# A change to a kernel

A Trainium2 kernel in raw Bass. Each change is traced through the code before it is run; then its result is given, and at the end why.

## The inputs

From the reference program:

~~~python
kernel_name = 'mk_seq_postln_d1_jaxref_r8_41af75'
~~~

The reference program's inputs, by name, type and shape:

~~~text
L0_attn_hidden_states: float32 [8, 512, 128]
L0_attn_W_in: float32 [512, 128]
L0_attn_conv_w: float32 [256, 4]
L0_attn_conv_b: float32 [256]
L0_attn_log_dt: float32 [256]
L0_attn_log_A_real: float32 [256, 8]
L0_attn_A_imag: float32 [256, 8]
L0_attn_C_re: float32 [256, 8]
L0_attn_C_im: float32 [256, 8]
L0_attn_D: float32 [256]
L0_attn_W_out: float32 [128, 256]
L0_ffn_gate_w: float32 [8, 128]
L0_ffn_gate_b: float32 [8]
L0_ffn_expert_bias: float32 [8]
L0_ffn_w1: float32 [8, 128, 512]
L0_ffn_b1: float32 [8, 512]
L0_ffn_w2: float32 [8, 512, 128]
L0_ffn_b2: float32 [8, 128]
~~~

## The kernel

This version passes the check below. Parts that the changes do not touch are left out, as marked.

~~~python
import math
from contextlib import ExitStack
import numpy as np
import concourse.bass as bass
from concourse import mybir
F32 = mybir.dt.float32
I32 = mybir.dt.int32
U32 = mybir.dt.uint32
ALU = mybir.AluOpType
ACT = mybir.ActivationFunctionType
AX = mybir.AxisListType
P = 128
BATCH, SEQ, DM = 8, 512, 128
CHAN, STATES, TAPS = 256, 8, 4
EXPERTS, DFF = 8, 512
TOKENS = BATCH * SEQ
CHUNK = P
CHUNKS = SEQ // CHUNK
TILES = TOKENS // P
PAIRS = TILES // 2
GH = 8
STRIPS, STRIP = 4, 32
PAIR = GH // STRIPS
GROUPS = CHAN // GH
LAGS = CHUNKS - 1
SCOLS = LAGS * BATCH
KLEN = CHUNK + 1
KROW = 2 * CHUNK
BLOCKS = TILES + EXPERTS - 1
REGION = TOKENS + P
EMPTY_ROW = EXPERTS // 2 * REGION
SLOT_ROWS = EMPTY_ROW + P
FILL_ROWS = 7
FILL_TURNS = SLOT_ROWS // P // FILL_ROWS
FILLS = (5, 5, 5, 4)
KINDS = EXPERTS + 1
MANY = 1000.0
EARLY_QUADS = 5
EARLY_BLOCKS = 12
assert EARLY_BLOCKS <= 4 * EARLY_QUADS - (EXPERTS - 1) and EARLY_BLOCKS % 4 == 0
QUADS = TILES // 4
SHORT_PAUSE, PAUSED_STORES = 128, 24
ROW = DM + 4
TOKEN_COL = DM
NO_TOKEN = 1 << 17
FCH = DFF // P
EPS = 1e-5
MAGIC = float(1.5 * 2 ** 23)
TWO_PI = 6.2831850
QUARTER = float(math.pi / 2)
TURN = float(1.0 / (2.0 * math.pi))
T_SLOTS = 8
LAG_ORDER = (3, 1, 2)
X_BANKS, Z_BANKS = (4, 5, 0, 1), (2, 3, 6, 7)
LEAD = 3
WARMING = 3
A_BATCH = 4
XPAD = TAPS - 1
FIRST = 2 * GH
EARLY = 14
UP_BANKS, SLOT_BANKS, DOWN_BANKS = (0, 1, 4, 5), (2, 3), (6, 7)
AHEAD = 2
HT_LEAD, F1_LEAD = 3, 2
ROWS_RING, OUT_RING, STAGE_RING, DEEP = 12, 12, 4, 4
X1_RING = 8
assert EARLY_BLOCKS == ROWS_RING and BLOCKS == 3 * ROWS_RING + 3
def wait_past(engine, semaphore, count):
    if not isinstance(count, int) or count > 0:
        engine.wait_ge(semaphore, count)
def wait_apart(engine, semaphore, count):
    if not isinstance(count, int) or count > 0:
        engine.wait_ge(semaphore, count)
        engine.nop(nofuse=True)
def build(nc, hidden_t, w_in_t, conv_w, conv_b, states, d_skip, w_out, gate_w_t,
          gate_b, expert_bias, w1, b1, w2, b2, out):
    kext = nc.dram_tensor("kernel_rows", [CHAN, KROW], F32).ap()
    rows_dram = nc.dram_tensor("decay_and_turns", [2, P * GROUPS], F32).ap()
    toeplitz = bass.AP(kext.tensor, 0, [[1, P], [KROW, CHAN], [1, CHUNK]])
    slots_dram = nc.dram_tensor("dispatched_rows", [SLOT_ROWS, ROW], F32).ap()
    out_rows = out.rearrange("b l d -> (b l) d")
    ctx = ExitStack()
    with ctx:
        def sb(name, shape, dt=F32):
            return ctx.enter_context(nc.sbuf_tensor(name, shape, dt))
        def sem(name):
            return ctx.enter_context(nc.semaphore(name))
        banks = ctx.enter_context(nc.psum_tensor("banks", [P, 8 * 512], F32))
        bank = [banks[:, i * 512:(i + 1) * 512] for i in range(8)]
        def backwards(i, at, count):
            return bass.AP(banks[:, :].tensor, i * 512 + at, [[8 * 512, P], [CHUNK, count], [-1, CHUNK]])
        X = sb("X", [P, CHAN, TILES])
        Z = sb("Z", [P, CHAN, TILES])
        BR = sb("BR", [P, 3 * 4096])
        CR = sb("CR", [P, GROUPS * KLEN])
        TR = sb("TR", [P, T_SLOTS * GH * CHUNK])
        RE = sb("RE", [P, 4096 + 3840])
        RW, EN = RE[:, 0:4096], RE[:, 4096:]
# ... lines 98 to 106 left out
        XT = sb("XT", [P, A_BATCH, XPAD + SEQ])
# ... lines 108 to 110 left out
        BC = Wx[:, :, :].rearrange("p t c -> p (t c)").rearrange("p (k m c) -> p k m c", k=2, m=4)
        V = Win[:, 0:2 * GH * SCOLS].rearrange("p (k h c) -> p k h c", k=2, h=GH)
# ... lines 113 to 128 left out
        LATE = 2048 + 384
        before = Win[:, 2 * GH * SCOLS:]
        ones = EN[:, 2048:2176]
        w_out_d = cbias[:, :]
        centre = sb("centre", [P, DM + EXPERTS])
        Wo = Wx[:, :, :].rearrange("p t c -> p (t c)")[:, 0:2 * (DM + EXPERTS)].rearrange("p (j c) -> p j c", j=2)
        gwT = sb("gwT", [P, EXPERTS])
        gbias = sb("gbias", [P, 3, EXPERTS])
        XG = EN[:, 2816:3328].rearrange("p (k h t) -> p k h t", k=2, h=GH)
        YT = EN[:, 3328:3840].rearrange("p (k c) -> p k c", k=2)
        GT = RW[:, 0:2048].rearrange("p (s k c) -> p s k c", s=2, k=4)
# ... lines 140 to 148 left out
        LG = EN[:, 3712:3744].rearrange("p (k e) -> p k e", k=4)
        first = EN[:, 3744:3776].rearrange("p (k e) -> p k e", k=4)
        top = EN[:, 3776:3784].rearrange("p (i k) -> p i k", i=2)
        def late(at, shape, dt=F32):
            view = CR[:, LATE + 768 + at:LATE + 768 + at + shape]
            return view if dt == F32 else view.bitcast(dt)
        pos = late(216, 4 * X1_RING, U32).rearrange("p (s k) -> p s k", s=X1_RING)
        posf = late(44, 4)
# ... lines 157 to 168 left out
        OH = EN[:, 0:80].rearrange("p (s e k) -> p s e k", s=2, e=EXPERTS)
# ... lines 170 to 179 left out
        XS = rows_home[:, 0:ROWS_RING * ROW].rearrange("p (s c) -> p s c", s=ROWS_RING)
        F = rows_home[:, 2048:2048 + OUT_RING * DM].rearrange("p (s c) -> p s c", s=OUT_RING)
        stage_home = Z[:, :, :].rearrange("p t c -> p (t c)")
        WS = stage_home[:, 0:STAGE_RING * DFF].rearrange("p (s c) -> p s c", s=STAGE_RING)
        HT = stage_home[:, 2048:2048 + DEEP * DFF].rearrange("p (s c) -> p s c", s=DEEP)
# ... lines 185 to 195 left out
        s_late = sem("late_weights_loaded")
        s_xt = [sem(f"batch_loaded{k}") for k in range(A_BATCH)]
        s_pad = sem("padding_zeroed")
        s_wo = sem("output_weights_loaded")
# ... lines 200 to 202 left out
        s_wop = sem("output_weights_extended")
        s_wox = sem("output_weights_copied")
        s_one = sem("ones_ready")
        s_warm = sem("warming_zeros_ready")
# ... lines 207 to 256 left out
        s_tp = sem("gated_transposed")
        s_gt = sem("gated_t_copied")
        s_o = sem("mixer_projected")
        s_sq = sem("squares_summed")
# ... lines 261 to 299 left out
        LOG_DT, LOG_A, A_IM, C_RE, C_IM = range(5)
        (DT, EA, AR, AI, TURNS, TH, EM1, ER, CM1, WR, WI, T1, T2, PP, QQ, AXX, AYY, MX, RAT, PHI, AMP, DEN, T3,
         T4) = range(24)
        def block_of(step, behind):
            n = step - behind
            return n if 0 <= n < BLOCKS else None
        def table_values(engine, which, n, last):
            return nc.values_load_multi_w_load_instructions(
                which[0:1, n:n + 4] if isinstance(n, int) else which[0:1, bass.ds(n, 4)], engines=[engine.engine], min_val=0, max_val=last,
                skip_runtime_bounds_check_because="the table is counted on the chip and clamped to its range")[1]
        def projected(slot, k):
            at = (k % 2) * (DM + EXPERTS)
            return bank[2 + slot * 2 + k // 2][:, at:at + DM + EXPERTS]
        def all_projected(slot, first_col, cols):
            pair = banks[:, (2 + slot * 2) * 512:(4 + slot * 2) * 512].rearrange("p (b c) -> p b c", b=2)
            return pair[:, :, 0:2 * (DM + EXPERTS)].rearrange("p b (k c) -> p b k c", k=2)[:, :, :, first_col:first_col + cols]
        def quad_of(step, behind):
            n = step - behind
            if not 0 <= n < QUADS:
                return None
            return n, n % 2, (n + A_BATCH) % BATCH
        def stage_weights(queue, n, e):
            wait_past(queue, s_up, n - (STAGE_RING - 1))
            queue.dma_start(WS[:, n % STAGE_RING, :], w1.rearrange("e d f -> (e d) f")[bass.ds(e * P, P), :])\
                 .then_inc(s_ws[n % STAGE_RING], 16)
        def load_batch(queue, b):
            slot = b % A_BATCH
            queue.dma_start(XT[:, slot, XPAD:], hidden_t[:, b, :]).then_inc(s_xt[slot], 16)
        block = ctx.enter_context(nc.Block(no_gpsimd_drain=True))
        @block.sync
        def _(sp):
            sp.dma_start(prm[:, :, :], states).then_inc(s_params, 16)
            sp.dma_start(cw_row[:, :], conv_w.rearrange("t c -> (t c)").unsqueeze(0)).then_inc(s_cw, 16)
            for b in range(2, A_BATCH):
                load_batch(sp, b)
            sp.dma_start(cbias[:, :], conv_b.to_broadcast([P, CHAN])).then_inc(s_cb, 16)
# ... lines 336 to 350 left out
            filled = 0
            for b in range(A_BATCH, BATCH):
                turns = FILLS[b - A_BATCH]
                sp.wait_ge(s_a, (b - A_BATCH) * 2 + 2)
                load_batch(sp, b)
                sp.dma_start(rows_of[:, filled:filled + turns, :],
# ... lines 357 to 362 left out
            def load_toeplitz(r, k):
                group = r * T_SLOTS + k
                if not isinstance(r, int):
                    sp.wait_ge(s_tm, group - (T_SLOTS - 1))
                sp.dma_start(Tring[:, k, :, :], toeplitz[:, bass.ds(group * GH, GH), :]).then_inc(s_t[k], 16)
# ... lines 368 to 377 left out
            sp.dma_start(B2.rearrange("p e d -> p (e d)"), b2.to_broadcast([P, EXPERTS * DM])).then_inc(s_ew, 16)
            for n in range(QUADS - A_BATCH):
                sp.wait_ge(s_o, n * 4 + 4)
                load_batch(sp, n)
            last_row = EMPTY_ROW
            def load_slots(n, row):
                slot, turn = n % ROWS_RING, n // ROWS_RING
                if turn:
                    old = n - ROWS_RING
                    sp.wait_ge(s_out[old % OUT_RING], (old // OUT_RING + 1) * 16)
                sp.dma_start(XS[:, slot, :], slots_dram[bass.ds(row, P), :]).then_inc(s_xs[slot], 16)
# ... lines 389 to 393 left out
            rows = table_values(sp, first_row, 0, last_row)
            sp.wait_ge(s_tp, QUADS * 4)
            for n in range(EARLY_QUADS):
                sp.wait_ge(s_sc[(n + A_BATCH) % BATCH], 64)
            for n in range(4):
                load_slots(n, rows[n])
            for g in range(4, BLOCKS, 4):
                if g == EARLY_BLOCKS:
                    sp.wait_ge(s_be2, 2)
                    sp.wait_ge(s_first, 2)
                    for n in range(EARLY_QUADS, QUADS):
                        sp.wait_ge(s_sc[(n + A_BATCH) % BATCH], 64)
                rows = table_values(sp, first_row, g, last_row)
                experts = table_values(sp, bexp, g, EXPERTS - 1)
# ... lines 408 to 413 left out
        def _(pool):
            nc.gpsimd.memset(XT[:, :, 0:XPAD], 0.0).then_inc(s_pad, 1)
            nc.gpsimd.iota(jrow[:, :], [[1, KLEN]], base=0, channel_multiplier=0, allow_small_or_imprecise_dtypes=True)
            nc.gpsimd.iota(tau[:, :], [[CHUNK, LAGS]], base=CHUNK - 1, channel_multiplier=-1,
                           allow_small_or_imprecise_dtypes=True)\
              .then_inc(s_pad, 1)
            nc.gpsimd.memset(YT[:, 1, 64:], 0.0).then_inc(s_yt0, 1)
# ... lines 421 to 440 left out
            def group_tables(r, k):
                g = r * 2 + k
                wait_apart(pool, s_s, g - 1)
                one = bass.ds(g, 1)
                falls = decay.rearrange("p m (s n g) -> p (m s) n g", s=STRIPS, g=GROUPS)[:, :, :, one].rearrange("p m n g -> p m (n g)")
                nc.gpsimd.tensor_tensor(
                    BC[:, k, 0:LAGS, :].rearrange("p m (s r n) -> p (m s) r n", s=STRIPS, r=2),
                    Btab[:, :, :, :, :, one].rearrange("p m s r n g -> p (m s) r (n g)"),
                    falls.unsqueeze(2).to_broadcast([P, LAGS * STRIPS, 2, PAIR * STATES]), ALU.mult).then_inc(s_bc, 1)
            pool.wait_ge(s_c, 2)
            nc.gpsimd.memset(ones, 1.0)
            nc.gpsimd.iota(erow, [[-1, EXPERTS]], base=EXPERTS, channel_multiplier=0, allow_small_or_imprecise_dtypes=True)
            def up_or_down(view, first_up, step_up, first_down, step_down):
                pairs = view.rearrange("p (q r) -> p r q", r=2)
                for r, at, step in ((0, first_up, step_up), (1, first_down, step_down)):
                    nc.gpsimd.iota(pairs[:, r, :], [[step, EXPERTS // 2]], base=at, channel_multiplier=0,
                                   allow_small_or_imprecise_dtypes=True)
            up_or_down(ebase, 0, REGION, 1 - REGION, -REGION)
            up_or_down(free_row, 0, REGION, 1 - REGION, -REGION)
# ... lines 460 to 464 left out
            for r, step in ((0, P), (1, -P)):
                nc.gpsimd.iota(row_steps[:, :, 0:EXPERTS].rearrange("p b (q r) -> p r b q", r=2)[:, r, :, :],
                               [[step, BLOCKS + 1], [0, EXPERTS // 2]], base=0, channel_multiplier=0,
                               allow_small_or_imprecise_dtypes=True)
            nc.gpsimd.iota(brow, [[1, BLOCKS + 1]], base=0, channel_multiplier=0, allow_small_or_imprecise_dtypes=True)
            pool.wait_ge(s_a, PAIRS)
            pool.wait_ge(s_bs, LAGS * 2)
# ... lines 472 to 478 left out
            def apart(columns):
                pauses[0] += 1
                nc.gpsimd.memset(pause[:, 0:columns], 0.0).then_inc(s_pause, 1)
                pool.wait_ge(s_pause, pauses[0])
            def quad_ready(n):
                wait_apart(pool, s_pos, n + 1)
                wait_apart(pool, s_x1, n + 1)
            def dispatch(n, k):
                batch = (n + A_BATCH) % BATCH
                pool.indirect_dma_start(slots_dram, bass.IndirectOffsetOnAxis(pos[:, batch, k:k + 1], 0),
                                        X1[:, batch, k, :], None).then_inc(s_sc[batch], 16)
            def store(n):
                slot = n % OUT_RING
                wait_apart(pool, s_f7, n + 1)
                if n < PAUSED_STORES:
                    apart(SHORT_PAUSE)
                pool.indirect_dma_start(
                    out_rows, bass.IndirectOffsetOnAxis(XS[:, n % ROWS_RING, TOKEN_COL:TOKEN_COL + 1].bitcast(U32), 0),
                    F[:, slot, :], None, bounds_check=TOKENS - 1, oob_is_err=False).then_inc(s_out[slot], 16)
            nc.gpsimd.memset(before, 0.0).then_inc(s_cconst, 1)
            pool.wait_ge(s_cconst, 1)
# ... lines 500 to 517 left out
            pool.indirect_dma_start(slots_dram, bass.IndirectOffsetOnAxis(empty_at, 0), empty_block, None)\
                .then_inc(s_empties, 16)
            for n in range(QUADS):
                quad_ready(n)
                for k in range(4):
# ... lines 523 to 527 left out
        def _(act):
# ... lines 529 to 538 left out
            def c_decay(groups):
                for g in groups:
                    last = nc.scalar.activation(Ctab[:, g, :], jrow[:, :], ACT.Exp, scale=sm[:, AR, g:g + 1])
                last.then_inc(s_ce, 1)
# ... lines 543 to 547 left out
            def keep_z(i, k):
                n = i * 4 + k
                if n == PAIRS - 1:
                    act.wait_ge(s_zlast, 1)
                else:
                    act.wait_ge(s_a, n + 1)
                nc.scalar.activation(z_groups[:, k % 2, :, :, i * 2 + k // 2, :],
                                     bank[Z_BANKS[k]][:, :].rearrange("p (j g c) -> p j g c", j=2, c=GH), ACT.Copy)\
                  .then_inc(s_z, 1)
            def state_sines(i):
                for q, scale, bias in ((1, TWO_PI, 0.0), (0, -TWO_PI, quarter[:, :])):
                    rows = Btab[:, LAG_ORDER[i] - 1, :, q, :, :].rearrange("p s n g -> p s (n g)")
                    if i == 0:
                        act.wait_ge(s_bt, 2)
                    elif q:
                        act.wait_ge(s_bw, i * 6 + 6)
                        nc.scalar.activation(Btab[:, LAG_ORDER[i] - 1, :, 0, :, :].rearrange("p s n g -> p s (n g)"), rows, ACT.Abs)\
                          .then_inc(s_ba, 1)
                    else:
                        act.wait_ge(s_ba, i)
                    nc.scalar.activation(rows, rows, ACT.Sin, scale=scale, bias=bias).then_inc(s_bs, 1)
            def state_decay(lag):
                nc.scalar.activation(decay[:, lag, :], decay_row, ACT.Exp, scale=tau[:, lag:lag + 1]).then_inc(s_be, 1)
            def c_sines(half):
                part = turnsC[:, half * 16:half * 16 + 16, :].rearrange("p g j -> p (g j)")
                act.wait_ge(s_ct, half + 1)
                nc.scalar.activation(part, part, ACT.Sin, scale=TWO_PI).then_inc(s_cs, 1)
            def c_turns(half):
                act.wait_ge(s_phi, 1)
                for g in range(half * 16, half * 16 + 16):
                    last = nc.scalar.activation(turnsC[:, g, :], jrow[:, :], ACT.Identity, scale=sm[:, TURNS, g:g + 1],
                                                bias=sm[:, PHI, g:g + 1])
                last.then_inc(s_cl, 1)
# ... lines 581 to 611 left out
            def group_input(r, k):
                g = r * 2 + k
                wait_past(act, s_s, g - 1)
                nc.scalar.activation(XG[:, k, :, :], X[:, bass.ds(g * GH, GH), :], ACT.Silu).then_inc(s_xg, 1)
            def group_product(r, k):
                g = r * 2 + k
                wait_past(act, s_y, g)
                nc.scalar.activation(BC[:, k, LAGS, :], Ctab[:, bass.ds(g, 1), 1:KLEN].rearrange("p g j -> p (g j)"),
                                     ACT.Copy).then_inc(s_cc, 1)
                act.wait_ge(s_tm, g + 1)
                later_first = backwards(k, CHUNK - 1, 2)
                nc.scalar.activation(YT[:, k, :].rearrange("p (j u) -> p j u", j=2), later_first, ACT.Copy).then_inc(s_yt, 1)
            act.wait_ge(s_xfirst, 1)
# ... lines 625 to 630 left out
            def gate_silu(r):
                part = Z[:, bass.ds(r * 2 * GH, 2 * GH), :].rearrange("p c t -> p (c t)")
                nc.scalar.activation(part, part, ACT.Silu).then_inc(s_zs, 1)
            def groups_and_gate(r):
                for k in range(2):
                    group_product(r, k)
                    group_input(r + 1, k)
                gate_silu(r + 1)
# ... lines 639 to 644 left out
            def copy_gated(s):
                at = quad_of(s, 0)
                if at:
                    n, slot, batch = at
                    wait_past(act, s_o, n * 4 - 4)
                    for j in range(2 if n else 1):
                        act.wait_ge(s_tp, n * 4 + (j * 2 + 2))
                        nc.scalar.activation(GT[:, slot, j * 2:j * 2 + 2, :].rearrange("p k c -> p (k c)"), bank[j],
                                             ACT.Copy).then_inc(s_gt, 1)
            def squares(s):
                at = quad_of(s, 1)
                if at:
                    n, slot, batch = at
                    wait_past(act, s_rs, n - 1)
                    for k in range(4):
                        act.wait_ge(s_o, n * 4 + (k // 2 * 2 + 2))
                        wait_past(act, s_sq, n * 4 + k)
                        nc.scalar.activation(square, projected(slot, k)[:, 0:DM], ACT.Square,
                                             accum_out=ssq[:, slot, k:k + 1]).then_inc(s_sq, 1)
            def deviation(s):
                at = quad_of(s, 1)
                if at:
                    n, slot, batch = at
                    act.wait_ge(s_sq, n * 4 + 4)
                    act.wait_ge(s_sqrt, 1)
                    nc.scalar.activation(sd[:, slot, :], ssq[:, slot, :], ACT.Sqrt, scale=1.0 / DM, bias=epscol[:, :])\
                      .then_inc(s_sd, 1)
            nc.scalar.activation(sd[:, 0, 0:1], epscol[:, :], ACT.Sqrt).then_inc(s_sqrt, 1)
            for s in range(QUADS + 1):
                if s != 1:
                    copy_gated(s)
# ... lines 676 to 679 left out
            def copy_slots(t, j):
                n = t * DEEP + j
                act.wait_ge(s_ep, n + 1)
                wait_past(act, s_up, n - (DEEP - 1))
                nc.scalar.activation(XsT[:, j % DEEP, :], bank[SLOT_BANKS[j % 2]][:, 0:P], ACT.Copy).then_inc(s_ext, 1)
            def expert_deviations(t, j, part):
                act.wait_ge(s_f4, t * DEEP + (j + 1))
                nc.scalar.activation(esd[:, part], emv[:, part, 1], ACT.Sqrt, bias=epscol[:, :]).then_inc(s_f5, 1)
            def bias_and_relu(t, j, experts):
                n = t * DEEP + j
                act.wait_ge(s_up, n + 1)
                wait_past(act, s_dn, n - (DEEP - 1))
                for c in range(FCH):
                    last = nc.scalar.activation(HT[:, j, c * P:c * P + P], bank[UP_BANKS[j]][:, c * P:c * P + P],
                                                ACT.Relu, bias=B1[:, bass.ds(experts[j] * FCH + c, 1)])
                last.then_inc(s_ht, 1)
            def hidden_turn(t, blocks, deviations):
                experts = table_values(act, bexp, t * DEEP, EXPERTS - 1)
                for j in range(DEEP):
                    if j < blocks - 1 or blocks == DEEP:
                        copy_slots(t, j + 1)
                    if j % 2 and deviations:
                        expert_deviations(t, j - DEEP, slice(j - 1, j + 1))
                    if j < blocks:
                        bias_and_relu(t, j, experts)
# ... lines 705 to 708 left out
            copy_slots(0, 0)
            hidden_turn(0, DEEP, False)
            hidden_turn(1, DEEP, True)
            act.wait_ge(s_be2, 3)
            turns = BLOCKS // DEEP
            with act.Fori(2, turns) as t:
                hidden_turn(t, DEEP, True)
            hidden_turn(turns, BLOCKS - turns * DEEP, True)
            expert_deviations(turns, 1, slice(0, 2))
            expert_deviations(turns, 2, slice(2, 3))
        @block.vector
        def _(dve):
            steps = [0]
            def done(instruction):
                steps[0] += 1
                instruction.then_inc(s_vstep, 1)
                dve.wait_ge(s_vstep, steps[0])
# ... lines 726 to 747 left out
            def bias(i, k):
                n = i * 4 + k
                dve.wait_ge(s_a, n + 1)
                b = bass.ds(i * 2 + k // 2, 1)
                tt(x_pairs[:, :, k % 2, :, b].rearrange("p c j b -> p j (c b)"),
                   bank[X_BANKS[k]][:, :].rearrange("p (j c) -> p j c", j=2),
                   cbias[:, :].unsqueeze(1).to_broadcast([P, 2, CHAN]), ALU.add).then_inc(s_xb, 1)
            def state_turns(i, step):
                lag = tau[:, LAG_ORDER[i] - 1:LAG_ORDER[i]]
                for half in range(2):
                    row = turns_row[:, half * 1024:half * 1024 + 1024].rearrange("p (s q) -> p s q", s=2)
                    part = Btab[:, LAG_ORDER[i] - 1, half * 2:half * 2 + 2, :, :, :].rearrange("p s r n g -> p s r (n g)")
                    cosine, sine = part[:, :, 0, :], part[:, :, 1, :]
                    if step:
                        dve.wait_ge(s_bw, i * 6 + ((step - 1) * 2 + half + 1))
                    if step == 0:
                        ts(cosine, row, lag, MAGIC, ALU.mult, ALU.add).then_inc(s_bw, 1)
                    elif step == 1:
                        ts(cosine, cosine, MAGIC, None, ALU.subtract).then_inc(s_bw, 1)
                    elif step == 2:
                        stt(sine, row, lag, cosine, ALU.mult, ALU.subtract).then_inc(s_bw, 1)
                    else:
                        stt(cosine, sine, -1.0, sine, ALU.mult, ALU.max).then_inc(s_bt, 1)
            dve.wait_ge(s_cb, 16)
# ... lines 772 to 815 left out
            def reflect(condition, about):
                done(ts(v(T2), v(PHI), -2.0, about, ALU.mult, ALU.add))
                done(tt(v(T2), v(T2), v(T1), ALU.mult))
                done(tt(v(PHI), v(PHI), v(T2), ALU.add))
# ... lines 820 to 829 left out
            dve.wait_ge(s_sel0, 1)
            at = bass.AP(TR[:, :].tensor, 0, [[T_SLOTS * GH * CHUNK, P], [4 * 32, GROUPS // 4], [32 + GH, 4], [1, GH]])
            tt(at, v(AMP).rearrange("p (a b) -> p a b", b=4).unsqueeze(3).to_broadcast([P, GROUPS // 4, 4, GH]),
               mask16[:, 0:GH].unsqueeze(1).unsqueeze(1).to_broadcast([P, GROUPS // 4, 4, GH]), ALU.mult).then_inc(s_sel, 1)
            def c_fraction(half):
                dve.wait_ge(s_cl, half + 1)
                wait_past(dve, s_ct, half)
                part, whole = turnsC[:, half * 16:half * 16 + 16, :], wholeC
                done(ts(whole, part, MAGIC, MAGIC, ALU.add, ALU.subtract))
                tt(part, part, whole, ALU.subtract).then_inc(s_ct, 1)
            def c_table(half):
                part = slice(half * 16, half * 16 + 16)
                dve.wait_ge(s_ce, 2)
                dve.wait_ge(s_cs, half + 1)
                tt(Ctab[:, part, :], Ctab[:, part, :], turnsC[:, part, :], ALU.mult).then_inc(s_c, 1)
            dve.wait_ge(s_rowl, 32)
# ... lines 846 to 875 left out
            for j in range(2):
                nc.vector.tensor_copy(Kx[:, j:j + 1, 0:CHUNK], backwards(j, CHUNK - 1, 1))\
                  .then_inc(s_kx, 1)
            dve.wait_ge(s_kx, 2)
            tt(Kx[:, :, CHUNK - 1], Kx[:, :, CHUNK - 1], dskip[:, :], ALU.add).then_inc(s_kx, 1)
            for k in range(1, 3):
                bias(3, k)
# ... lines 883 to 887 left out
            def states(r, k):
                g = r * 2 + k
                dve.wait_ge(s_s, g + 1)
                wait_past(dve, s_y, g)
                shape = [P, STRIPS, PAIR, SCOLS]
                stt(V[:, k, :, :].rearrange("p (s h) c -> p s h c", s=STRIPS),
                    bank[6 + k][:, 0:PAIR * SCOLS].rearrange("p (h c) -> p h c", h=PAIR).unsqueeze(1).to_broadcast(shape),
                    sm[:, AMP, bass.ds(g, 1)],
                    mask8[:, :].rearrange("p (s h) -> p s h", s=STRIPS).unsqueeze(3).to_broadcast(shape), ALU.mult, ALU.mult)\
                    .then_inc(s_v, 1)
            def output(r, k):
                g = r * 2 + k
                group = X[:, bass.ds(g * GH, GH), :]
                gates = Z[:, bass.ds(g * GH, GH), :].rearrange("p h t -> p (h t)").rearrange("p (t h) -> p h t", h=GH)
                dve.wait_ge(s_zs, r + 1)
                dve.wait_ge(s_y, g + 2)
                tt(group, bank[4 + k][:, 0:GH * TILES].rearrange("p (h t) -> p h t", h=GH), gates, ALU.mult).then_inc(s_yc, 1)
            dve.wait_ge(s_a, PAIRS)
            dve.wait_ge(s_const, 3)
            dve.wait_ge(s_late, 64)
            ts(centre[:, 0:DM], ident[:, :], 1.0 / DM, None, ALU.subtract).then_inc(s_ctr, 1)
            tt(gbias[:, 2, :], gbias[:, 0, :], gbias[:, 1, :], ALU.add).then_inc(s_ctr, 1)
            states(0, 0)
# ... lines 911 to 917 left out
            dve.wait_ge(s_gwp, 1)
            nc.vector.tensor_copy(centre[:, DM:], bank[2][:, 0:EXPERTS]).then_inc(s_gw, 1)
            output(GROUPS // 2 - 1, 1)
            dve.wait_ge(s_wop, 1)
            nc.vector.tensor_copy(Wo.rearrange("p j c -> p (j c)"), bank[3][:, 0:2 * (DM + EXPERTS)])\
              .then_inc(s_wox, 1)
            def scale(s):
                at = quad_of(s, 1)
                if at:
                    n, slot, batch = at
                    dve.wait_ge(s_sd, n + 1)
                    nc.vector.reciprocal(rs[:, slot, :], sd[:, slot, :]).then_inc(s_rs, 1)
            def each_expert(a):
                return a.unsqueeze(2).to_broadcast([P, 4, EXPERTS])
            def hot(slot):
                return OH[:, slot, :, 0:4].rearrange("p e k -> p k e")
            def choose(s):
                at = quad_of(s, 1)
                if at:
                    n, slot, batch = at
                    dve.wait_ge(s_o, n * 4 + 4)
                    dve.wait_ge(s_rs, n + 1)
# ... lines 940 to 957 left out
            def normalize_quad(s):
                at = quad_of(s, 1)
                if at:
                    n, slot, batch = at
                    tt(X1[:, batch, :, 0:DM].rearrange("p (b k) c -> p b k c", b=2), all_projected(slot, 0, DM),
                       rs[:, slot, :].rearrange("p (b k) -> p b k", b=2).unsqueeze(3).to_broadcast([P, 2, 2, DM]),
                       ALU.mult).then_inc(s_x1, 1)
            def places(s):
                at = quad_of(s, 2)
                if at:
                    n, slot, batch = at
                    dve.wait_ge(s_cp, n + 1)
                    wait_past(dve, s_pl, n * 4)
# ... lines 971 to 977 left out
                    dve.wait_ge(s_pl, n * 4 + 4)
                    stt(pos[:, batch, :], posf, -1.0, posf, ALU.mult, ALU.max).then_inc(s_pos, 1)
            c = lambda i: cnt[:, i, :]
            blocks, taken = c(1)[:, 0:EXPERTS], c(5)[:, 0:EXPERTS]
            def kinds_of(at, end):
                count = end - at
                shape = [P, count, KINDS]
                return (count, lambda a: a.unsqueeze(1).to_broadcast(shape), brow[:, 0:count].unsqueeze(2).to_broadcast(shape),
                        passed[:, 0:count, :], begun[:, 0:count, :], block_rows[:, 0:count, :])
            def blocks_by_expert(quads, at):
                if at:
                    done(ts(taken, c(3)[:, 0:EXPERTS], -1.0, float(EARLY_BLOCKS), ALU.mult, ALU.add))
                    done(stt(taken, taken, 0.0, blocks, ALU.max, ALU.min))
                dve.wait_ge(s_pl, quads * 4)
                done(stt(blocks, free_row, 1.0 / P, full_from[:, 1 if at else 0, :], ALU.mult, ALU.subtract))
                done(ts(blocks, blocks, MAGIC, MAGIC, ALU.add, ALU.subtract))
                if at:
                    done(tt(blocks, blocks, taken, ALU.subtract))
                done(nc.vector.tensor_tensor_scan(c(2), ones[:, 0:1].to_broadcast([P, KINDS]), c(1), 0.0, ALU.mult, ALU.add))
            def experts_of_blocks(at, end):
                count, each_kind, each_block, over, under, rows = kinds_of(at, end)
                tt(c(3), c(2), c(1), ALU.subtract)
                done(tt(over, each_kind(c(2)), each_block, ALU.is_le))
                tt(under, each_kind(c(3)), each_block, ALU.is_le)
                done(nc.vector.tensor_reduce(bexpf[:, 0:count], over, AX.X, ALU.add))
                ts(bexp[:, at:end], bexpf[:, 0:count], EXPERTS - 1.0, None, ALU.min).then_inc(s_be2, 2 if at else 1)
                if at:
                    done(tt(c(4), c(3), c(5), ALU.subtract))
            def rows_of_kinds(at, end):
                count, each_kind, each_block, over, under, rows = kinds_of(at, end)
                tt(c(4), c(4) if at else c(3), back, ALU.mult)
                done(tt(under, under, over, ALU.subtract))
                done(tt(c(4), c(4), base, ALU.add))
            def rows_of_blocks(at, end):
                count, each_kind, each_block, over, under, rows = kinds_of(at, end)
                done(tt(rows, row_steps[:, 0:count, :], each_kind(c(4)), ALU.add))
                done(tt(rows, rows, under, ALU.mult))
                done(nc.vector.tensor_reduce(bstart[:, 0:count], rows, AX.X, ALU.add))
                nc.vector.tensor_copy(first_row[:, at:end], bstart[:, 0:count]).then_inc(s_first, 1)
                dve.wait_ge(s_first, 2 if at else 1)
            dve.wait_ge(s_yc, GROUPS + LEAD)
            dve.wait_ge(s_cconst, 2)
# ... lines 1020 to 1025 left out
            dve.wait_ge(s_tp, 4)
            nc.vector.tensor_copy(GT[:, 0, 2:4, :].rearrange("p k c -> p (k c)"), bank[1]).then_inc(s_gt, 1)
            for s in range(QUADS + 2):
                places(s)
                scale(s)
# ... lines 1031 to 1039 left out
            def residual(n):
                slot = n % OUT_RING
                dve.wait_ge(s_dn, n + 1)
                wait_past(dve, s_out[slot], n // OUT_RING * 16)
                tt(F[:, slot, :], bank[DOWN_BANKS[n % 2]][:, 0:P], XS[:, n % ROWS_RING, 0:DM], ALU.add).then_inc(s_f1, 1)
            def scales_of(n):
                last = min(n + 1, BLOCKS - 1)
                part = slice(n % DEEP, last % DEEP + 1)
                dve.wait_ge(s_f5, n // 2 + 1)
                nc.vector.reciprocal(ers[:, part], esd[:, part]).then_inc(s_f6, 1)
            def second_bias(n, e):
                slot = n % OUT_RING
                dve.wait_ge(s_f1, n + (F1_LEAD + 1))
                tt(F[:, slot, :], F[:, slot, :], B2[:, bass.ds(e, 1), :].rearrange("p e d -> p (e d)"), ALU.add)\
                  .then_inc(s_f2, 1)
            def normalize(n):
                slot, deep = n % OUT_RING, n % DEEP
                dve.wait_ge(s_f6, n // 2 + 1)
                ts(F[:, slot, :], F[:, slot, :], emv[:, deep, 0:1], ers[:, deep:deep + 1], ALU.subtract, ALU.mult)\
                  .then_inc(s_f7, 1)
            def moments(n):
                slot, deep = n % OUT_RING, n % DEEP
                dve.wait_ge(s_f2, n + 1)
                nc.vector.bn_stats(est[:, deep, :], F[:, slot, :]).then_inc(s_f3, 1)
                wait_apart(dve, s_f3, n + 1)
                nc.vector.bn_aggr(emv[:, deep, :], est[:, deep, :]).then_inc(s_f4, 1)
            experts = table_values(dve, bexp, 0, EXPERTS - 1)
            for new in range(BLOCKS + 2):
                if new < BLOCKS:
                    residual(new)
                if new >= 2 and new % 2 == 0:
                    scales_of(new - 2)
                if new < BLOCKS:
                    second_bias(new, experts[new % 4])
                if new >= 2:
                    normalize(new - 2)
                if new < BLOCKS:
                    moments(new)
                    if new == 0:
                        blocks_by_expert(QUADS, EARLY_BLOCKS)
                    elif new == 1:
                        experts_of_blocks(EARLY_BLOCKS, BLOCKS + 1)
                    elif new == 2:
                        rows_of_kinds(EARLY_BLOCKS, BLOCKS + 1)
                    elif new == 3:
                        rows_of_blocks(EARLY_BLOCKS, BLOCKS + 1)
                    if new % 4 == 3 and new + 1 < BLOCKS:
                        if new + 1 == EARLY_BLOCKS:
                            dve.wait_ge(s_be2, 2)
                        experts = table_values(dve, bexp, new + 1, EXPERTS - 1)
        @block.tensor
        def _(pe):
            mm = nc.tensor.matmul
            def project_gates(k, j, slot):
                at = XPAD + (k % 2 * 2 + j) * CHUNK
                return mm(bank[Z_BANKS[k]][:, j * CHAN:(j + 1) * CHAN], XT[:, slot, at:at + CHUNK], Win[:, CHAN:],
                          start=True, stop=True)
            def project(i, k):
                n = i * 4 + k
                batch = i * 2 + k // 2
                slot = batch % A_BATCH
                pe.wait_ge(s_xt[slot], (batch // A_BATCH + 1) * 16)
                wait_past(pe, s_xb, n - 3)
                wait_past(pe, s_z, n - 3)
                if i == 3 and k >= 2:
                    pe.wait_ge(s_kx, k - 1)
                def project_x(j):
                    chunk = k % 2 * 2 + j
                    for tap in range(TAPS):
                        at = chunk * CHUNK + tap
                        last = mm(bank[X_BANKS[k]][:, j * CHAN:(j + 1) * CHAN], XT[:, slot, at:at + CHUNK], Wx[:, tap, :],
                                  start=(tap == 0), stop=(tap == TAPS - 1))
                    return last
                def project_z(j):
                    return project_gates(k, j, slot)
                if n < PAIRS - 1:
                    for j in range(2):
                        last = project_x(j)
                        if n >= 2:
                            last = project_z(j)
                    last.then_inc(s_a, 1)
                else:
                    project_x(0)
                    project_x(1).then_inc(s_a, 1)
                    project_z(0)
                    project_z(1).then_inc(s_zlast, 1)
            pe.wait_ge(s_warm, 1)
            for j in range(WARMING):
                mm(bank[0][:, 0:CHAN], Wx[:, 0, 0:P], Wx[:, 0, :], start=True, stop=True)
            pe.wait_ge(s_one, 1)
            pe.wait_ge(s_cw, 16)
            for j in range(2):
                mm(bank[6 + j][:, :], one_row[:, :], cw_row[:, j * 512:j * 512 + 512], start=True, stop=True).then_inc(s_cwb, 1)
            pe.wait_ge(s_win, 16)
            pe.wait_ge(s_xt[0], 16)
            for k in range(2):
                for j in range(2):
                    project_gates(k, j, 0)
            pe.wait_ge(s_wx, 2)
            pe.wait_ge(s_pad, 1)
            steps = [(i, k) for i in range(4) for k in range(4)]
            for i, k in steps[:13]:
                project(i, k)
            pe.wait_ge(s_xb, 12)
            pe.wait_ge(s_sel, 1)
            pe.wait_ge(s_c, 2)
            for q in range(4):
                for strip in range(4):
                    for half in range(2):
                        g = half * 16 + strip * 4 + q
                        last = mm(bank[half][strip * 32:strip * 32 + 32, 0:CHUNK], Sel[:, g, :], Ctab[:, g, 0:CHUNK],
                                  start=(q == 0), stop=(q == 3))
            last.then_inc(s_kp, 1)
            for i, k in steps[13:]:
                project(i, k)
            def sum_states(r, k):
                g = r * T_SLOTS + k
                s = bank[6 + k % 2]
                xg = XG[:, k % 2, :, :]
                out_s = s[:, 0:PAIR * SCOLS].rearrange("p (h c) -> p h c", h=PAIR)
                pe.wait_ge(s_xg, g + 1)
                pe.wait_ge(s_bc, g + 1)
                pe.wait_ge(s_v, g + (LEAD - 1))
                for lag in range(LAGS):
                    cols = SCOLS - lag * BATCH
                    for strip in range(STRIPS):
                        at = slice(strip * STRIP, (strip + 1) * STRIP)
                        last = mm(out_s[at, :, lag * BATCH:], BC[:, k % 2, lag, at],
                                  xg[:, strip * PAIR:(strip + 1) * PAIR, 0:cols], start=(lag == 0), stop=(lag == LAGS - 1))
                last.then_inc(s_s, 1)
            def convolve(r, k):
                g = r * T_SLOTS + k
                yt = bank[k % 2]
                xg = XG[:, k % 2, :, :]
                pe.wait_ge(s_xg, g + 1)
                pe.wait_ge(s_t[k], (r + 1) * 16)
                pe.wait_ge(s_yt, g + (LEAD - 1))
                for h in range(GH):
                    at, part = h // 4 * P, h % 4 * TILES
                    last = mm(yt[part:part + TILES, at:at + P], xg[:, h, :], Tring[:, k, h, :], start=True, stop=True)
                last.then_inc(s_tm, 1)
            def finish(r, k):
                g, slot = r * T_SLOTS + k, k % 2
                y = bank[4 + slot]
                pe.wait_ge(s_yt, g + (LEAD + 1))
                pe.wait_ge(s_yc, g + (LEAD - 1))
                for j in range(2):
                    mm(y[:, j * P:(j + 1) * P], YT[:, slot, j * P:(j + 1) * P], ident[:, :], start=(j == 0), stop=False,
                       is_transpose=True)
                pe.wait_ge(s_v, g + (LEAD + 1))
                pe.wait_ge(s_cc, g + (LEAD + 1))
                mm(y[:, 0:GH * TILES].rearrange("p (h t) -> p h t", h=GH)[:, :, BATCH:], BC[:, slot, LAGS, :],
                   V[:, slot, :, :], start=False, stop=True).then_inc(s_y, 1)
            pe.wait_ge(s_xb, PAIRS - 1)
            pe.wait_ge(s_z, PAIRS - 1)
            pe.wait_ge(s_kx, 2)
            pe.wait_ge(s_const, 3)
            pe.wait_ge(s_yt0, 1)
            with pe.Fori(0, GROUPS // T_SLOTS) as r:
                for k in range(T_SLOTS):
                    convolve(r, k)
                    sum_states(r, k)
                    finish(r, k - 1)
            pe.wait_ge(s_ctr, 2)
            pe.wait_ge(s_late, 64)
            mm(bank[2][:, 0:EXPERTS], centre[:, 0:DM], gwT[:, :], start=True, stop=True).then_inc(s_gwp, 1)
            finish(GROUPS // T_SLOTS - 1, T_SLOTS - 1)
            pe.wait_ge(s_gw, 1)
            pe.wait_ge(s_wo, 16)
            for j in range(2):
                last = mm(bank[3][:, j * (DM + EXPERTS):(j + 1) * (DM + EXPERTS)], w_out_d[:, j * P:j * P + P], centre[:, :],
                          start=True, stop=True)
            last.then_inc(s_wop, 1)
            pe.wait_ge(s_yc, GROUPS + LEAD)
            def transpose_gated(s):
                at = quad_of(s, 0)
                if at:
                    n, slot, batch = at
                    for k in range(4):
                        wait_past(pe, s_gt, n * 2 + (k // 2 - 1))
                        for j in range(2):
                            at = (k % 2) * 256 + j * P
                            last = nc.tensor.transpose(bank[k // 2][:, at:at + P], X[:, j * P:j * P + P, batch + k * BATCH],
                                                       ident[:, :])
                        last.then_inc(s_tp, 1)
            def output_projection(s):
                at = quad_of(s, 1)
                if at:
                    n, slot, batch = at
                    wait_past(pe, s_x1, n - 1)
                    wait_past(pe, s_sq, (n - 1) * 4)
                    pe.wait_ge(s_wox, 1)
                    pe.wait_ge(s_xt[batch % A_BATCH], 32 + 16 * (batch < A_BATCH))
                    for k in range(4):
                        pe.wait_ge(s_gt, n * 2 + (k // 2 + 1 if n else 2))
                        at = XPAD + k * CHUNK
                        mm(projected(slot, k), XT[:, batch % A_BATCH, at:at + CHUNK], centre[:, :], start=True, stop=False)
                        for j in range(2):
                            last = mm(projected(slot, k), GT[:, slot, k, j * P:j * P + P], Wo[:, j, :], start=False,
                                      stop=(j == 1))
                        last.then_inc(s_o, 1)
            def count(s):
                at = quad_of(s, 2)
                if at:
                    n, slot, batch = at
                    pe.wait_ge(s_oh, n + 1)
                    pe.wait_ge(s_oc, 2)
                    wait_past(pe, s_pl, (n - 1) * 4)
                    counted = bank[6 + slot][:, 0:40]
                    mm(counted, before[:, :], OH[:, slot, :, :].rearrange("p e k -> p (e k)"), start=True, stop=False)
                    pe.wait_ge(s_upto, n + 1)
                    mm(counted, ones[:, :], upto[:, slot, :], start=False, stop=True).then_inc(s_cp, 1)
            pe.wait_ge(s_cconst, 2)
            for s in range(QUADS + 1):
                if s != 1:
                    transpose_gated(s)
                if s == 2:
                    count(s)
                output_projection(s)
                if s == 1:
                    transpose_gated(s)
                if s != 2:
                    count(s)
            def transpose_slots(r, m):
                n, slot = r * ROWS_RING + m, m % ROWS_RING
                pe.wait_ge(s_xs[slot], (r + (m // ROWS_RING + 1)) * 16)
                wait_past(pe, s_ext, n - 1)
                nc.tensor.transpose(bank[SLOT_BANKS[m % 2]][:, 0:P], XS[:, slot, 0:DM], ident[:, :]).then_inc(s_ep, 1)
            def up(r, m):
                n, stage = r * ROWS_RING + m, m % STAGE_RING
                pe.wait_ge(s_ws[stage], (r * (ROWS_RING // STAGE_RING) + (m // STAGE_RING + 1)) * 16)
                pe.wait_ge(s_ext, n + 1)
                wait_past(pe, s_ht, n + (HT_LEAD - 3))
                for c in range(FCH):
                    last = mm(bank[UP_BANKS[m % 4]][:, c * P:c * P + P], WS[:, stage, c * P:c * P + P], XsT[:, m % DEEP, :],
                              start=True, stop=True)
                last.then_inc(s_up, 1)
            def down(r, m, experts):
                n = r * ROWS_RING + m
                pe.wait_ge(s_ht, n + (HT_LEAD + 1))
                pe.wait_ge(s_f1, n + (F1_LEAD - 1))
                e = bass.ds(experts[m % 4], 1)
                for c in range(FCH):
                    last = mm(bank[DOWN_BANKS[m % 2]][:, 0:P], HT[:, m % DEEP, c * P:c * P + P],
                              W2[:, e, c * DM:(c + 1) * DM].rearrange("p e d -> p (e d)"),
                              start=(c == 0), stop=(c == FCH - 1))
                last.then_inc(s_dn, 1)
            pe.wait_ge(s_sq, (QUADS - 1) * 4)
            pe.wait_ge(s_x1, QUADS - 1)
            count(QUADS + 1)
            transpose_slots(0, 0)
            transpose_slots(0, 1)
            up(0, 0)
            pe.wait_ge(s_ew, 32)
            pe.wait_ge(s_be2, 1)
            pe.wait_ge(s_sq, QUADS * 4)
            pe.wait_ge(s_x1, QUADS)
            transpose_slots(0, 2)
            up(0, 1)
            pe.wait_ge(s_pl, QUADS * 4)
            with pe.Fori(0, BLOCKS // ROWS_RING) as r:
                pe.wait_ge(s_be2, r + 1)
                for m in range(ROWS_RING):
                    transpose_slots(r, m + 3)
                    up(r, m + 2)
                    if m % 4 == 0:
                        experts = table_values(pe, bexp, r * ROWS_RING + m, EXPERTS - 1)
                    down(r, m, experts)
            tail = BLOCKS // ROWS_RING
            up(tail, 2)
            experts = table_values(pe, bexp, BLOCKS - 3, EXPERTS - 1)
            for m in range(3):
                down(tail, m, experts)
_ORDER = ("hidden_t", "w_in_t", "conv_w", "conv_b", "states", "d_skip",
          "w_out", "gate_w_t", "gate_b", "expert_bias", "w1", "b1", "w2", "b2")
def kernel(**inputs):
    import numpy as _np
    import concourse.bacc as _bacc
    from concourse import mybir as _mybir
    from concourse.bass_utils import run_bass_kernel_spmd as _run
    a = {name: _np.asarray(value) for name, value in inputs.items()}
    def by_group(x):
        return x.reshape((GH, GROUPS) + x.shape[1:]).swapaxes(0, 1).reshape(x.shape)
    def by_state(x):
        x = x.reshape(STRIPS, PAIR, GROUPS, STATES).transpose(0, 1, 3, 2).reshape(STRIPS, 1, PAIR * STATES, GROUPS)
        return _np.concatenate([x, x], axis=1).reshape(P, GROUPS)
    hidden = a["L0_attn_hidden_states"]
    w_in = a["L0_attn_W_in"]
    laid = {
        "hidden_t": hidden.transpose(2, 0, 1),
        "w_in_t": _np.concatenate([by_group(w_in[:CHAN]), by_group(w_in[CHAN:])]).T,
        "conv_w": by_group(a["L0_attn_conv_w"]).T,
        "conv_b": by_group(a["L0_attn_conv_b"])[None],
        "states": _np.stack([by_state(x) for x in (
            _np.broadcast_to(a["L0_attn_log_dt"][:, None], (CHAN, STATES)), a["L0_attn_log_A_real"],
            a["L0_attn_A_imag"], a["L0_attn_C_re"], a["L0_attn_C_im"])], axis=1),
        "d_skip": by_group(a["L0_attn_D"]).reshape(2, P).T,
        "w_out": by_group(a["L0_attn_W_out"].T).T,
        "gate_w_t": a["L0_ffn_gate_w"].T,
        "gate_b": a["L0_ffn_gate_b"][None],
        "expert_bias": a["L0_ffn_expert_bias"][None],
        "w1": a["L0_ffn_w1"],
        "b1": a["L0_ffn_b1"].reshape(EXPERTS, FCH, P).transpose(2, 0, 1).reshape(P, EXPERTS * FCH),
        "w2": a["L0_ffn_w2"].reshape(EXPERTS, FCH, P, DM).transpose(2, 0, 1, 3).reshape(P, EXPERTS * FCH * DM),
        "b2": a["L0_ffn_b2"].reshape(1, EXPERTS * DM),
    }
    nc = _bacc.Bacc("TRN2", target_bir_lowering=False, num_devices=1)
    arrays, args = {}, []
    for name in _ORDER:
        x = _np.ascontiguousarray(laid[name])
        arrays[name] = x
        args.append(nc.dram_tensor(name, x.shape, _mybir.dt.from_np(x.dtype), kind="ExternalInput").ap())
    args.append(nc.dram_tensor("out", (BATCH, SEQ, DM), F32, kind="ExternalOutput").ap())
    build(nc, *args)
    result = _run(nc, [arrays], core_ids=[0])
    return result.results[0]["out"]
~~~

## The check

Each version is built for the chip and then run in the instruction-level simulator with its race detector on. The run must end, and the outputs must be finite and agree with the reference within bounds. A version can fail by a data race, a semaphore race, a deadlock, NaN or inf, wrong values, a read of memory that it has not written, or a refusal by the build. The simulator fills memory that was never written with NaN and refuses most reads of bytes that still belong to an earlier tile. The race detector takes semaphore waits and drains, with what follows from them, as order. Queue order serves between TensorE's matmuls and transposes, except in the row-tile case below; on another engine it does not order a compute instruction's write after an earlier compute instruction's read, whatever the distance. It also counts as data races, when nothing orders them, two engines on one PSUM bank and 32-partition quadrant, reads included; two matmuls from different row tiles of one tiling mode into one bank and quadrant; and two Pool instructions in which different Q7 cores both read or both write the same 16 partitions, the cores being counted from each operand's start partition. A wait on an engine's compute instruction covers its earlier compute instructions. Most reads of SBUF or PSUM bytes last written under another tensor's name are refused, padding included.

## Change 1, to the kernel above

~~~diff
--- before.py
+++ after.py
@@ -1222,21 +1222,26 @@
                             last = nc.tensor.transpose(bank[k // 2][:, at:at + P], X[:, j * P:j * P + P, batch + k * BATCH],
                                                        ident[:, :])
                         last.then_inc(s_tp, 1)
-            def output_projection(s):
+            def residual_projection(s):
                 at = quad_of(s, 1)
                 if at:
                     n, slot, batch = at
+                    pe.wait_ge(s_wox, 1)
                     wait_past(pe, s_x1, n - 1)
                     wait_past(pe, s_sq, (n - 1) * 4)
-                    pe.wait_ge(s_wox, 1)
                     pe.wait_ge(s_xt[batch % A_BATCH], 32 + 16 * (batch < A_BATCH))
                     for k in range(4):
-                        pe.wait_ge(s_gt, n * 2 + (k // 2 + 1 if n else 2))
                         at = XPAD + k * CHUNK
-                        mm(projected(slot, k), XT[:, batch % A_BATCH, at:at + CHUNK], centre[:, :], start=True, stop=False)
+                        mm(projected(slot, k), XT[:, batch % A_BATCH, at:at + CHUNK], centre[:, :], start=(k % 2 == 0), stop=False)
+            def gated_projection(s, half):
+                at = quad_of(s, 1)
+                if at:
+                    n, slot, batch = at
+                    pe.wait_ge(s_gt, n * 2 + half + 1 if n else 2)
+                    for k in (half * 2, half * 2 + 1):
                         for j in range(2):
                             last = mm(projected(slot, k), GT[:, slot, k, j * P:j * P + P], Wo[:, j, :], start=False,
-                                      stop=(j == 1))
+                                      stop=(k % 2 == 1 and j == 1))
                         last.then_inc(s_o, 1)
             def count(s):
                 at = quad_of(s, 2)
@@ -1250,15 +1255,18 @@
                     pe.wait_ge(s_upto, n + 1)
                     mm(counted, ones[:, :], upto[:, slot, :], start=False, stop=True).then_inc(s_cp, 1)
             pe.wait_ge(s_cconst, 2)
-            for s in range(QUADS + 1):
-                if s != 1:
+            transpose_gated(0)
+            for s in range(1, QUADS + 1):
+                if s > 2:
                     transpose_gated(s)
+                residual_projection(s)
+                gated_projection(s, 0)
                 if s == 2:
                     count(s)
-                output_projection(s)
-                if s == 1:
+                gated_projection(s, 1)
+                if s <= 2:
                     transpose_gated(s)
-                if s != 2:
+                else:
                     count(s)
             def transpose_slots(r, m):
                 n, slot = r * ROWS_RING + m, m % ROWS_RING
~~~

### Trace

1. The diff, in order.
   - `output_projection` becomes `residual_projection` (XT by `centre`) and `gated_projection(s, half)` (GT by `Wo`). These use banks 2 to 5, `s_wox`, `s_x1`, `s_sq`, `s_xt`, `s_gt` and `s_o`.
   - The `s_wox` wait moves ahead of the `s_x1` and `s_sq` waits.
   - The residual matmul's `start` goes from True to `k % 2 == 0`. The last `stop` goes from `j == 1` to `k % 2 == 1 and j == 1`.
   - The `s_gt` wait moves from each k to each half, after all four residual matmuls.
   - The driver loop starts at 1. Transpose 0 is hoisted, transpose 2 moves behind quad 1's projection, and count of quad 0 sits between the halves of quad 1.

2. Which calls run? QUADS = 8.
   - Start: transpose quad 0.
   - s=1: residual 0, gated 0 halves 0 and 1, transpose quad 1. The dropped `count(1)` had n = -1 and did nothing.
   - s=2: residual 1, gated 1 half 0, count 0, gated 1 half 1, transpose quad 2.
   - s=3: transpose 3, residual 2, both halves, count 1.
   - s=8: transpose has n=8, so None; residual 7, both halves, count 6.
   - `count(QUADS + 1)` later does quad 7. Every quad gets one transpose, one projection and one count, so totals stay at s_tp 32, s_o 32, s_cp 8.

3. Do the accumulation bits survive the new order? `projected(slot, k)` puts k=0,1 in bank 2+2*slot at columns 0:136 and 136:272, and k=2,3 in the next bank. Residual k=0 has start=True. The Trainium skill's PSUM page says this clears the bits of the whole 2 KiB bank on the quadrants written, here all four (128 output partitions), then writes 0:136 and sets their bits. Residual k=1 has start=False on columns whose bits are now clear, so it overwrites and sets them. Had k=1 also started, k=0's bits would be cleared before its gated matmuls. With the diff's flag they stay set, and the gated matmuls of k=0 and k=1 add. The same holds for k=2,3.

4. Stale bits on reuse? Quad 2 returns to bank 2 with bits set by quad 0. Its k=0 clears the whole bank before k=1 writes, so nothing of quad 0 is added. Between residual and gated matmuls only `count` can intervene, at bank 6+slot; transposes use banks 0 and 1. No foreign start touches banks 2 to 5 mid-group.

5. Does the missing stop on k=0 matter? The same page says `last_mm` has no observable effect. `finish` already opens a bank with one start, enters columns 128:256 with start=False, and puts its stop on a strided subset. Readers wait for pairs: `squares` uses `n * 4 + (k // 2 * 2 + 2)`, and `choose` uses `n * 4 + 4`. The second of a pair is the one with stop=True, so no reader enters a half-finished bank.

6. Do residual matmuls now write banks still being read, since they precede the `s_gt` wait?
   - Quad 0, banks 2 and 3: bank 2's reader is the `centre` copy, covered by `s_gw`. Bank 3's is the `Wo` copy, covered by `pe.wait_ge(s_wox, 1)` at the top.
   - Quad 1, banks 4 and 5: last read by `output`, covered by `pe.wait_ge(s_yc, GROUPS + LEAD)` before the loop.
   - Quad 2, banks 2 and 3: waits s_x1 >= 1 and s_sq >= 4, the normalization and squares of quad 0.
   - Quad 7: s_x1 >= 6 and s_sq >= 24, covering quad 5, the last user of that slot.
   The body of `choose` is partly left out; the unchanged s_x1 threshold is what guarded its bank reads before too.

7. XT inputs. Quad 0 reads slot 0 after s_xt[0] >= 32; quad 4 reads batch 0 after 48. SP reloads slot n after `s_o >= n * 4 + 4`. Those increments come from gated matmuls issued after quad n's residual matmuls, and TensorE matmuls complete in program order. The overwrite is ordered.

8. GT inputs. `n * 2 + half + 1 if n else 2` parses as the whole sum or 2. Quad 0 waits 2, covering the ACT copy and the DVE copy. Quad 1 waits 3 then 4; quad 7 waits 15 then 16. Could ACT's quad 1 copy supply quad 0's second count? It needs s_tp >= 6, and transpose 1 is issued after gated 0 has waited for 2. No. The overwrite of GT slot 0 by quad 2 waits s_o >= 4, after all quad 0 reads.

9. Transpose 2 moved later: do banks 0 and 1 still have their guards? It waits s_gt >= 3 before bank 0 and >= 4 before bank 1. Gated 1 has already seen both, so these pass at once.

10. Does the delayed transpose make a cycle? ACT at s=2 sits in `copy_gated(2)` until s_tp >= 12. PE needs s_gt 3 and 4 first, from ACT's quad 1 copy. Its exact place is left out, but the `s != 1` guard puts it outside the leading call. PE also needs count 0's s_oh and s_upto. DVE enters s=2 with `places`, waiting s_cp >= 1, so quad 0's choice must come from its s=1 work, which needs s_o >= 4 and s_sd >= 1. ACT's quad 0 squares and deviation need only s_o and s_rs thresholds already met. The squares of quad 1 follow `copy_gated(2)`, but PE asks nothing of them before transpose 2: residual 1 waits `(n - 1) * 4` = 0. The chain closes without a cycle, as far as the printed lines show.

11. Could count 0 sit too late? It needs nothing from gated 1 half 1 and follows half 0, which needs only s_gt 3. DVE's `places(2)` is released by it, and `choose` for quad 1 then waits s_o >= 8, issued next. At s=3, transpose 3 waits s_gt 5 and 6 from quad 2's copies, freed by transpose 2. Residual 2 follows count 0, as before.

12. Operands: shapes and memories are the old ones, and no new buffer exists. `at` and `last` are local and assigned before use.

13. Weighing: no fault was found. The riskiest access is residual k=1 with start=False into columns 136:272, closed by the k=0 matmul with `start=(k % 2 == 0)` clearing that bank first. What remains is the left-out part of the ACT and DVE quad loops. The forecast is that the version passes.

Verdict before the run: it passes the check (chance of passing: 93 in 100).

### Result

The version passed the check. It also gave the right result on a Trainium2 chip.

## Why change 1 passed

A near version failed with a data race:

~~~text
PsumBankConflict: PSUM bank conflict (core 0): DVE READ(banks) and the earlier PE WRITE(banks) both use PSUM bank 3, partitions 0-31, and nothing orders them: the earlier instruction is PE instruction #951 and engine DVE is only synchronized with PE instructions through #939.
Prior Instruction I-4443 :  PE Matmult out=[dt.float32@banks_set+1672:[[4096, 128], [1, 136]]] in=[dt.float32@centre_set:[[136, 128], [1, 136]], dt.float32@XT_set+387:[[2060, 128], [1, 128]]] start_tensor_calc=False stop_tensor_calc=False tile_size=(128, 128) tile_position=(0, 0) 
[cut]
~~~

From that version to this one:

~~~diff
--- before.py
+++ after.py
@@ -1227,4 +1227,5 @@
                 if at:
                     n, slot, batch = at
+                    pe.wait_ge(s_wox, 1)
                     wait_past(pe, s_x1, n - 1)
                     wait_past(pe, s_sq, (n - 1) * 4)
@@ -1237,10 +1238,9 @@
                 if at:
                     n, slot, batch = at
-                    pe.wait_ge(s_wox, 1)
                     pe.wait_ge(s_gt, n * 2 + half + 1 if n else 2)
                     for k in (half * 2, half * 2 + 1):
                         for j in range(2):
                             last = mm(projected(slot, k), GT[:, slot, k, j * P:j * P + P], Wo[:, j, :], start=False,
-                                      stop=(j == 1))
+                                      stop=(k % 2 == 1 and j == 1))
                         last.then_inc(s_o, 1)
             def count(s):
~~~

The place most easily broken is PSUM bank 3. DVE copies `Wo` out of `bank[3][:, 0:2 * (DM + EXPERTS)]`, columns 0:272. Quad 0's residual matmuls for k=2 and 3 write exactly those columns, now ahead of the `s_gt` wait. `pe.wait_ge(s_yc, GROUPS + LEAD)` does not help: the last `output` precedes the copy on DVE. What closes it is `pe.wait_ge(s_wox, 1)` at the top of `residual_projection`, since the copy itself increments `s_wox`.

The near version held that wait in `gated_projection`, after the residual writes. Its message shows the PE write at `banks_set+1672`, which is 3*512+136, with `XT_set+387`, which is XPAD+3*128: k=3, slot 0. The DVE reader is likely the `Wo` copy; its address is cut. DVE was synchronized only through PE #939, the write is #951. The rule that two engines on one bank and quadrant must be ordered comes from the message and the Trainium skill's PSUM page.

The stop flag also differs between the two, but it orders nothing. The shared bank stays correct because only the even k has `start=(k % 2 == 0)`: by the PSUM page it clears the whole bank's bits, so the odd k overwrites and both then accumulate.

The trace in hindsight. Step 6 decided it: bank 3's reader is the `Wo` copy, "covered by `pe.wait_ge(s_wox, 1)` at the top". The near run confirms that risk. Step 13 ranked the start flag as riskiest; steps 3 and 4 close that one.

One false step, 10: squares and deviation "need only s_o and s_rs thresholds already met". For quad 0 the `s_rs` wait is never issued (n-1 = -1), while `deviation` also waits s_sq >= 4 and s_sqrt >= 1. Both come from ACT's own earlier instructions, so the chain still closes.

Steps 6, 10 and 11 leaned on partly left-out ACT and DVE quad loops. The pass settles the doubts about a cycle and about `choose` in this build; the separate chip run gave the right result.

To carry over. When a matmul is hoisted ahead of a semaphore wait, list the last reader of each PSUM bank it writes, including one-off setup copies such as `Wo`, and check that the wait on that reader stands before the hoisted write.
